# Raw Bass kernel for group norm, 1x1-conv q/k/v, column attention, output conv and residual, software-pipelined over all five engines with double-buffered samples

A Trainium2 kernel in raw Bass, reviewed for correctness before it was run.

## The reference

~~~python
import numpy as np
import jax
import jax.numpy as jnp
def _softmax(x, axis=-1):
    return jax.nn.softmax(x, axis=axis)
def _gelu(x):
    return jax.nn.gelu(x, approximate=True)
def _silu(x):
    return jax.nn.silu(x)
def _sigmoid(x):
    return jax.nn.sigmoid(x)
def _layernorm(x, axis=-1, eps=1e-5):
    m = jnp.mean(x, axis=axis, keepdims=True)
    v = jnp.var(x, axis=axis, keepdims=True)
    return (x - m) / jnp.sqrt(v + eps)
def _scatter_add(tgt, idx, src, axis=0):
    return tgt.at[idx].add(src)
def _segment_sum(src, seg, n):
    return jax.ops.segment_sum(src, seg, n)
kernel_name = 'mk_conv_preact_d1_conv_nchw128_236278'
def setup_inputs(seed: int = 0):
    np.random.seed(seed)
    _w = jnp.asarray
    def _rec_inputs():
        import jax
        import jax.numpy as jnp
        _gk = jax.random.key(seed)
        x = -0.000125 + 0.9999 * jax.random.normal(jax.random.fold_in(_gk, 1), (16, 128, 256, 64), jnp.float32)
        return x
    x = _rec_inputs()
    def _L0_conv_setup():
        import jax, jax.numpy as jnp
        import numpy as np
        def _conv1x1_relu(x, w, b):
            y = jnp.einsum('oc,bchw->bohw', w, x) + b[None, :, None, None]
            return jax.nn.relu(y)
        key = jax.random.key(seed)
        ks = jax.random.split(key, 9)
        B, C, H, W = (16, 128, 256, 64)
        s = 1.0 / np.sqrt(C)
        return {'rep': jax.random.normal(ks[0], (B, C, H, W), jnp.float32), 'wq': jax.random.normal(ks[1], (C, C), jnp.float32) * s, 'bq': jax.random.normal(ks[2], (C,), jnp.float32) * 0.02, 'wk': jax.random.normal(ks[3], (C, C), jnp.float32) * s, 'bk': jax.random.normal(ks[4], (C,), jnp.float32) * 0.02, 'wv': jax.random.normal(ks[5], (C, C), jnp.float32) * s, 'bv': jax.random.normal(ks[6], (C,), jnp.float32) * 0.02, 'wfc': jax.random.normal(ks[7], (C, C), jnp.float32) * s, 'bfc': jax.random.normal(ks[8], (C,), jnp.float32) * 0.02}
    _L0_conv_all = _L0_conv_setup()
    _L0_conv_in = {k: v for k, v in _L0_conv_all.items() if k in ('wq', 'bq', 'wk', 'bk', 'wv', 'bv', 'wfc', 'bfc', )}
    del _L0_conv_all
    return {
        "x": x,
        "L0_conv_wq": _L0_conv_in["wq"],
        "L0_conv_bq": _L0_conv_in["bq"],
        "L0_conv_wk": _L0_conv_in["wk"],
        "L0_conv_bk": _L0_conv_in["bk"],
        "L0_conv_wv": _L0_conv_in["wv"],
        "L0_conv_bv": _L0_conv_in["bv"],
        "L0_conv_wfc": _L0_conv_in["wfc"],
        "L0_conv_bfc": _L0_conv_in["bfc"],
    }
def reference(x, L0_conv_wq, L0_conv_bq, L0_conv_wk, L0_conv_bk, L0_conv_wv, L0_conv_bv, L0_conv_wfc, L0_conv_bfc):
    import jax
    import jax.numpy as jnp
    def _L0_conv_ref(rep, wq, bq, wk, bk, wv, bv, wfc, bfc):
        import jax, jax.numpy as jnp
        import numpy as np
        def _conv1x1_relu(x, w, b):
            y = jnp.einsum('oc,bchw->bohw', w, x) + b[None, :, None, None]
            return jax.nn.relu(y)
        C = rep.shape[1]
        q = _conv1x1_relu(rep, wq, bq).transpose(0, 3, 2, 1)
        k = _conv1x1_relu(rep, wk, bk).transpose(0, 3, 2, 1)
        v = _conv1x1_relu(rep, wv, bv).transpose(0, 3, 2, 1)
        attn = jnp.einsum('bwhc,bwgc->bwhg', q, k) / jnp.sqrt(jnp.asarray(C, q.dtype))
        attn = jax.nn.softmax(attn, axis=-1)
        out = jnp.einsum('bwhg,bwgc->bwhc', attn, v)
        out = out.transpose(0, 3, 2, 1)
        return _conv1x1_relu(out, wfc, bfc)
    def _gn(v, G=32, eps=1e-5):
        B_, C_, H_, W_ = v.shape
        g = v.reshape(B_, G, C_ // G, H_, W_)
        m = jnp.mean(g, axis=(2, 3, 4), keepdims=True)
        s = jnp.var(g, axis=(2, 3, 4), keepdims=True)
        return ((g - m) / jnp.sqrt(s + eps)).reshape(v.shape)
    def _ln_c(v, eps=1e-6):
        m = jnp.mean(v, axis=1, keepdims=True)
        s = jnp.var(v, axis=1, keepdims=True)
        return (v - m) / jnp.sqrt(s + eps)
    def _ln_t(v, eps=1e-5):
        m = jnp.mean(v, axis=-1, keepdims=True)
        s = jnp.var(v, axis=-1, keepdims=True)
        return (v - m) / jnp.sqrt(s + eps)
    def _to_tokens(v):
        B_, C_, H_, W_ = v.shape
        return v.reshape(B_, C_, H_ * W_).transpose(0, 2, 1)
    def _from_tokens(t, like):
        B_, C_, H_, W_ = like.shape
        return t.transpose(0, 2, 1).reshape(B_, C_, H_, W_)
    x = x + _L0_conv_ref(_gn(x), L0_conv_wq, L0_conv_bq, L0_conv_wk, L0_conv_bk, L0_conv_wv, L0_conv_bv, L0_conv_wfc, L0_conv_bfc)
    return x
_drawn_inputs = setup_inputs
def setup_inputs(seed=0):
    import zlib
    import numpy as np
    out = dict(_drawn_inputs(seed))
    spreads = {}
    factors = {'L0_conv_wq': 3.861,
     'L0_conv_bq': 8.0,
     'L0_conv_wk': 3.132,
     'L0_conv_bk': 8.0,
     'L0_conv_bv': 7.481,
     'L0_conv_bfc': 3.952}
    for name, (base, spread) in spreads.items():
        noise = np.random.default_rng([zlib.crc32(name.encode()), seed]).standard_normal(out[name].shape)
        drawn = base * np.exp(spread * noise) if base else spread * noise
        out[name] = jnp.asarray(drawn.astype(out[name].dtype))
    for name, factor in factors.items():
        out[name] = (out[name] * factor).astype(out[name].dtype)
    return out
~~~

## The kernel

A first version; none has passed the check yet.

The kernel keeps two whole samples in SBUF and walks 512 column pairs through a pipeline spread over PE, ACT, DVE, Pool and the SP DMA queue, ordered by hand-written semaphores. Group-norm statistics for the next sample are measured while the current one is processed. The projections and scores use three-term fp16 hi/lo products, and the value bias is folded in as `max(vx, -bv)` with `bv` added back after attention. Sample loads and stores are split into eight chunks, each with its own `loaded` and `stored` semaphore, and samples 0 and 1 are prefetched at the start.

~~~python
from contextlib import ExitStack
import concourse.bass as bass
from concourse import mybir
F32 = mybir.dt.float32
F16 = mybir.dt.float16
ALU = mybir.AluOpType
ACT = mybir.ActivationFunctionType
AX = mybir.AxisListType
PAIR = 2
CHUNKS = 8
LEAD = 3
GROUPS = 32
EPS = 1e-5
def build(nc, x, wq, bq, wk, bk, wv, bv, wfc, bfc, out):
    B, C, H, W = x.shape
    PAIRS = W // PAIR
    N = B * PAIRS
    HW = H * W
    COLS = PAIR * H
    HALVES = H // 128
    GC = C // GROUPS
    CHUNK = HW // CHUNKS
    PIECE = 512
    PIECES = HW // PIECE
    PER_CHUNK = CHUNK // PIECE
    SCALE = float(C) ** -0.5
    assert C == 128 and H == 256 and COLS == 512 and B % 2 == 0 and PAIRS == 32
    x_dram = x.rearrange("b c h w -> b c (h w)")
    out_dram = out.rearrange("b c h w -> b c (h w)")
    with ExitStack() as ctx:
        def sb(name, shape, dt=F32):
            return ctx.enter_context(nc.sbuf_tensor(name, shape, dt))
        def bank(name):
            return ctx.enter_context(nc.psum_tensor(name, [128, 512], F32))
        def sem(name):
            return ctx.enter_context(nc.semaphore(name))
        X = [sb(f"x_sample{n}", [C, HW]) for n in range(2)]
        Xhw = [t[:, :].rearrange("c (h w) -> c h w", w=W) for t in X]
        xn = [sb(f"xn{n}", [C, COLS]) for n in range(2)]
        x_hi = [sb(f"x_hi{n}", [C, COLS], F16) for n in range(2)]
        x_lo = [sb(f"x_lo{n}", [C, COLS], F16) for n in range(2)]
        q32, k32 = sb("q32", [C, COLS]), sb("k32", [C, COLS])
        q_hi, q_lo = sb("q_hi", [C, COLS], F16), sb("q_lo", [C, COLS], F16)
        k_hi, k_lo = sb("k_hi", [C, COLS], F16), sb("k_lo", [C, COLS], F16)
        v_sb = [sb(f"v{n}", [128, PAIR, HALVES, C]) for n in range(2)]
        probs = [[sb(f"probs{n}_w{w}", [128, HALVES, H]) for w in range(PAIR)] for n in range(2)]
        probsT = [sb(f"probsT_w{w}", [128, HALVES, H]) for w in range(PAIR)]
        negmax = [sb(f"negmax_w{w}", [128, HALVES]) for w in range(PAIR)]
        sums = [sb(f"sums_w{w}", [128, HALVES]) for w in range(PAIR)]
        rsum = [sb(f"rsum_w{w}", [128, HALVES]) for w in range(PAIR)]
        o_hi, o_lo = sb("o_hi", [C, COLS], F16), sb("o_lo", [C, COLS], F16)
        y = sb("y", [C, COLS])
        ident = sb("ident", [128, 128])
        w_raw = sb("w_raw", [128, 4, C])
        wT_hi, wT_lo = sb("wT_hi", [C, 4, C], F16), sb("wT_lo", [C, 4, C], F16)
        b_raw = sb("b_raw", [C, 4])
        bq_scaled = sb("bq_scaled", [C, 1])
        bv_row = sb("bv_row", [1, C])
        minus_one = sb("minus_one", [1, 128])
        neg_bv = sb("neg_bv", [128, PAIR * HALVES, C])
        pieces = sb("pieces", [C, PIECES, 6])
        stat = sb("stat", [C, 32])
        statT, spreadT = sb("statT", [C, 32]), sb("spreadT", [C, 32])
        groupT = sb("groupT", [C, 32 // GC])
        group = sb("group", [C, 32])
        group_sq = sb("group_sq", [C, 32])
        var_eps = sb("var_eps", [C, 1])
        minus_half = sb("minus_half", [C, 1])
        mean_g = sb("mean_g", [C, 1])
        rstd_g = sb("rstd_g", [C, 1])
        q_ps, k_ps, vf_ps, o_ps = bank("q_ps"), bank("k_ps"), bank("vf_ps"), bank("o_ps")
        s_ps = [bank(f"s_ps{w}") for w in range(PAIR)]
        t_ps = [bank(f"t_ps{w}") for w in range(PAIR)]
        params_in = sem("params_in")
        loaded = [sem(f"loaded{c}") for c in range(CHUNKS)]
        stored = [sem(f"stored{c}") for c in range(CHUNKS)]
        ident_done, wT_in_psum, wT_split, setup_vec = sem("ident_done"), sem("wT_in_psum"), sem("wT_split"), sem("setup_vec")
        xn_done, x_hi_done, x_lo_done = sem("xn_done"), sem("x_hi_done"), sem("x_lo_done")
        q_in_psum, k_in_psum, v_in_psum = sem("q_in_psum"), sem("k_in_psum"), sem("v_in_psum")
        q32_done, k32_done, v_done = sem("q32_done"), sem("k32_done"), sem("v_done")
        q_hi_done, q_lo_done, k_hi_done, k_lo_done = sem("q_hi_done"), sem("q_lo_done"), sem("k_hi_done"), sem("k_lo_done")
        s_in_psum = [sem(f"s_in_psum_w{w}") for w in range(PAIR)]
        max_done = [sem(f"max_done_w{w}") for w in range(PAIR)]
        exp_done = [sem(f"exp_done_w{w}") for w in range(PAIR)]
        rsum_done = [sem(f"rsum_done_w{w}") for w in range(PAIR)]
        probs_done = [sem(f"probs_done_w{w}") for w in range(PAIR)]
        t_in_psum = [sem(f"t_in_psum_w{w}") for w in range(PAIR)]
        probsT_done = [sem(f"probsT_done_w{w}") for w in range(PAIR)]
        o_in_psum, o_hi_done, o_lo_done = sem("o_in_psum"), sem("o_hi_done"), sem("o_lo_done")
        f_in_psum, y_done, res_done = sem("f_in_psum"), sem("y_done"), sem("res_done")
        stat_chain, var_done, rstd_done = sem("stat_chain"), sem("var_done"), sem("rstd_done")
        def live(j):
            return not isinstance(j, int) or 0 <= j < N
        def wait(eng, semaphore, value):
            if not isinstance(value, int) or value > 0:
                eng.wait_ge(semaphore, value)
        def steps(eng, step, first, last):
            lo, hi = max(first, LEAD), min(last, N - LEAD - 1)
            hi -= (hi - lo + 1) % 2
            for i in range(first, lo):
                step(i, i % 2)
            with_loop = hi >= lo
            if with_loop:
                with eng.Fori(lo, hi, 2) as i:
                    step(i, lo % 2)
                    step(i + 1, (lo + 1) % 2)
            for i in range(hi + 1 if with_loop else lo, last + 1):
                step(i, i % 2)
        block = ctx.enter_context(nc.Block())
        @block.sync
        def _(sp):
            for c in range(CHUNKS):
                sp.dma_start(X[0][:, c * CHUNK:(c + 1) * CHUNK],
                             x_dram[0, :, c * CHUNK:(c + 1) * CHUNK]).then_inc(loaded[c], 16)
                if c == 0:
                    for n, w_dram in enumerate((wq, wk, wv, wfc)):
                        sp.dma_start(w_raw[:, n, :], w_dram).then_inc(params_in, 16)
                    for n, b_dram in enumerate((bq, bk, bv, bfc)):
                        sp.dma_start(b_raw[:, n:n + 1], b_dram.rearrange("(c a) -> c a", a=1)).then_inc(params_in, 16)
                    sp.dma_start(bv_row[:, :], bv.rearrange("(a c) -> a c", a=1)).then_inc(params_in, 16)
            for c in range(CHUNKS):
                sp.dma_start(X[1][:, c * CHUNK:(c + 1) * CHUNK],
                             x_dram[1, :, c * CHUNK:(c + 1) * CHUNK]).then_inc(loaded[c], 16)
            def store(s, buf):
                sp.wait_ge(res_done, (s + 1) * PAIRS)
                for c in range(CHUNKS):
                    sp.dma_start(out_dram[s, :, c * CHUNK:(c + 1) * CHUNK],
                                 X[buf][:, c * CHUNK:(c + 1) * CHUNK]).then_inc(stored[c], 16)
            def load(s, buf):
                for c in range(CHUNKS):
                    sp.wait_ge(stored[c], (s - 1) * 16)
                    sp.dma_start(X[buf][:, c * CHUNK:(c + 1) * CHUNK],
                                 x_dram[s, :, c * CHUNK:(c + 1) * CHUNK]).then_inc(loaded[c], 16)
            with sp.Fori(0, B - 3, 2) as s:
                for buf in range(2):
                    store(s + buf, buf)
                    load(s + buf + 2, buf)
            for s in (B - 2, B - 1):
                store(s, s % 2)
            for c in range(CHUNKS):
                sp.wait_ge(stored[c], B * 16)
        @block.tensor
        def _(pe):
            def product(psum, pairs):
                for n, (stationary, moving) in enumerate(pairs):
                    last = nc.tensor.matmul(psum, stationary, moving, start=(n == 0), stop=(n == len(pairs) - 1))
                return last
            def step(i, par):
                nxt = 1 - par
                if live(i):
                    wait(pe, x_lo_done, i + 1)
                    wait(pe, x_hi_done, i + 1)
                    wait(pe, y_done, i - 2)
                    wait(pe, v_done, i)
                    for t in range(PAIR * HALVES):
                        tok = slice(t * 128, (t + 1) * 128)
                        last = product(vf_ps[:, t * C:(t + 1) * C],
                                       [(x_hi[par][:, tok], wT_hi[:, 2, :]), (x_hi[par][:, tok], wT_lo[:, 2, :]),
                                        (x_lo[par][:, tok], wT_hi[:, 2, :])])
                    last.then_inc(v_in_psum, 1)
                    wait(pe, q_hi_done, i + 1)
                    wait(pe, k_hi_done, i + 1)
                    wait(pe, k_lo_done, i + 1)
                    wait(pe, q_lo_done, i + 1)
                    for w in range(PAIR):
                        wait(pe, exp_done[w], i)
                        for a in range(HALVES):
                            rows = slice(w * H + a * 128, w * H + (a + 1) * 128)
                            keys = slice(w * H, (w + 1) * H)
                            last = product(s_ps[w][:, a * H:(a + 1) * H],
                                           [(q_hi[:, rows], k_hi[:, keys]), (q_hi[:, rows], k_lo[:, keys]),
                                            (q_lo[:, rows], k_hi[:, keys])])
                        last.then_inc(s_in_psum[w], 1)
                if live(i + 1):
                    wait(pe, x_hi_done, i + 2)
                    wait(pe, x_lo_done, i + 2)
                    for m, psum, read, ready in ((0, q_ps, q32_done, q_in_psum), (1, k_ps, k32_done, k_in_psum)):
                        wait(pe, read, i + 1)
                        product(psum[:, :], [(wT_hi[:, m, :], x_hi[nxt][:, :]), (wT_lo[:, m, :], x_hi[nxt][:, :]),
                                             (wT_hi[:, m, :], x_lo[nxt][:, :])]).then_inc(ready, 1)
                if live(i - 1):
                    for w in range(PAIR):
                        wait(pe, probs_done[w], i)
                        wait(pe, probsT_done[w], i - 1)
                        for a in range(HALVES):
                            for b in range(HALVES):
                                last = nc.tensor.transpose(t_ps[w][:, b * H + a * 128:b * H + (a + 1) * 128],
                                                           probs[nxt][w][:, a, b * 128:(b + 1) * 128], ident[:, :])
                        last.then_inc(t_in_psum[w], 1)
                if live(i - 2):
                    wait(pe, o_hi_done, i - 1)
                    wait(pe, o_lo_done, i - 1)
                    wait(pe, v_done, min(i + 1, N) if isinstance(i, int) else i + 1)
                    wait(pe, y_done, i - 2)
                    product(vf_ps[:, :], [(wT_hi[:, 3, :], o_hi[:, :]), (wT_lo[:, 3, :], o_hi[:, :]),
                                          (wT_hi[:, 3, :], o_lo[:, :])]).then_inc(f_in_psum, 1)
                if live(i - 1):
                    wait(pe, o_hi_done, i - 1)
                    wait(pe, o_lo_done, i - 1)
                    wait(pe, v_done, i)
                    for w in range(PAIR):
                        wait(pe, probsT_done[w], i)
                        last = product(o_ps[:, w * H:(w + 1) * H],
                                       [(v_sb[nxt][:, w, b, :], probsT[w][:, b, :]) for b in range(HALVES)])
                    last.then_inc(o_in_psum, 1)
            pe.wait_ge(ident_done, 2)
            pe.wait_ge(params_in, 9 * 16)
            for n in range(4):
                last = nc.tensor.transpose(q_ps[:, n * C:(n + 1) * C], w_raw[:, n, :], ident[:, :])
            last.then_inc(wT_in_psum, 1)
            pe.wait_ge(setup_vec, 1)
            nc.tensor.matmul(k_ps[:, 0:C], minus_one[:, :], bv_row[:, :], start=True, stop=True).then_inc(wT_in_psum, 1)
            pe.wait_ge(wT_split, 4)
            steps(pe, step, -1, N + 1)
        @block.scalar
        def _(act):
            def softmax_exp(j, par, w):
                wait(act, max_done[w], j + 1)
                wait(act, t_in_psum[w], j - 1)
                wait(act, probs_done[w], j)
                for a in range(HALVES):
                    last = nc.scalar.activation(probs[par][w][:, a, :], s_ps[w][:, a * H:(a + 1) * H], ACT.Exp,
                                                bias=negmax[w][:, a:a + 1], accum_out=sums[w][:, a:a + 1])
                last.then_inc(exp_done[w], 1)
            def step(i, par):
                nxt = 1 - par
                if live(i - 1):
                    softmax_exp(i - 1, nxt, 1)
                if live(i + 2):
                    wait(act, xn_done, i + 3)
                    wait(act, v_in_psum, i + 1)
                    nc.scalar.activation(x_hi[par][:, :], xn[par][:, :], ACT.Copy).then_inc(x_hi_done, 1)
                if live(i - 2):
                    wait(act, o_in_psum, i - 1)
                    wait(act, f_in_psum, i - 2)
                    wait(act, o_lo_done, i - 2)
                    nc.scalar.activation(o_hi[:, :], o_ps[:, :], ACT.Identity,
                                         bias=b_raw[:, 2:3]).then_inc(o_hi_done, 1)
                if live(i):
                    softmax_exp(i, par, 0)
                if live(i + 1):
                    wait(act, q_in_psum, i + 2)
                    wait(act, q_lo_done, i + 1)
                    nc.scalar.activation(q32[:, :], q_ps[:, :], ACT.Relu, bias=bq_scaled[:, :],
                                         scale=SCALE).then_inc(q32_done, 1)
                    wait(act, k_in_psum, i + 2)
                    wait(act, k_lo_done, i + 1)
                    nc.scalar.activation(k32[:, :], k_ps[:, :], ACT.Relu, bias=b_raw[:, 1:2]).then_inc(k32_done, 1)
                if live(i - 1):
                    wait(act, t_in_psum[0], i)
                    wait(act, o_in_psum, i - 1)
                    nc.scalar.activation(probsT[0][:, :, :], t_ps[0][:, :].rearrange("p (b h) -> p b h", h=H),
                                         ACT.Copy).then_inc(probsT_done[0], 1)
                if live(i + 1):
                    wait(act, q32_done, i + 2)
                    wait(act, s_in_psum[1], i + 1)
                    nc.scalar.activation(q_hi[:, :], q32[:, :], ACT.Copy).then_inc(q_hi_done, 1)
                if live(i - 2):
                    wait(act, f_in_psum, i - 1)
                    wait(act, res_done, i - 2)
                    nc.scalar.activation(y[:, :], vf_ps[:, :], ACT.Relu, bias=b_raw[:, 3:4]).then_inc(y_done, 1)
            act.wait_ge(params_in, 9 * 16)
            act.wait_ge(setup_vec, 2)
            steps(act, step, -2, N + 1)
        @block.gpsimd
        def _(pool):
            def rstd(s):
                pool.wait_ge(var_done, s + 1)
                nc.gpsimd.tensor_tensor(rstd_g[:, :], var_eps[:, :], minus_half[:, :], ALU.pow).then_inc(rstd_done, 1)
            def step(i, par):
                nxt = 1 - par
                if live(i - 1):
                    wait(pool, rsum_done[1], i)
                    for a in range(HALVES):
                        last = nc.gpsimd.tensor_scalar(probs[nxt][1][:, a, :], probs[nxt][1][:, a, :],
                                                       rsum[1][:, a:a + 1], 1.0, ALU.mult, ALU.mult)
                    last.then_inc(probs_done[1], 1)
                if live(i + 2):
                    wait(pool, x_hi_done, i + 3)
                    nc.gpsimd.tensor_tensor(x_lo[par][:, :], xn[par][:, :], x_hi[par][:, :],
                                            ALU.subtract).then_inc(x_lo_done, 1)
                if live(i + 1):
                    wait(pool, k_hi_done, i + 2)
                    nc.gpsimd.tensor_tensor(k_lo[:, :], k32[:, :], k_hi[:, :], ALU.subtract).then_inc(k_lo_done, 1)
                    wait(pool, q_hi_done, i + 2)
                    nc.gpsimd.tensor_tensor(q_lo[:, :], q32[:, :], q_hi[:, :], ALU.subtract).then_inc(q_lo_done, 1)
            nc.gpsimd.memset(ident[:, :], 0.0).then_inc(ident_done, 1)
            pool.wait_ge(ident_done, 1)
            nc.gpsimd.affine_select(out=ident[:, :], in_=ident[:, :], compare_op=ALU.not_equal, fill=1.0, base=0,
                                    pattern=[[-1, 128]], channel_multiplier=1).then_inc(ident_done, 1)
            pool.wait_ge(setup_vec, 1)
            rstd(0)
            steps(pool, step, -2, PAIRS - LEAD - 1)
            with pool.Fori(1, B) as s:
                rstd(s)
                with pool.Fori(0, PAIRS - 1, 2) as p:
                    step(s * PAIRS + p - LEAD, 1)
                    step(s * PAIRS + p - LEAD + 1, 0)
            for i in range(N - LEAD, N + 1):
                step(i, i % 2)
        @block.vector
        def _(dve):
            def measure(s, buf, n):
                return nc.vector.bn_stats(pieces[:, n, :], X[buf][:, bass.ds(n * PIECE, PIECE)])
            def chained(s, n, instruction):
                instruction.then_inc(stat_chain, 1)
                dve.wait_ge(stat_chain, s * CHAIN + n)
            CHAIN = 12
            def spread(s, n, source, result):
                chained(s, n, nc.vector.transpose(statT[:, :], source))
                chained(s, n + 1, nc.vector.tensor_reduce(groupT[:, :], statT[:, :].rearrange("p (g c) -> p g c", c=GC),
                                                          AX.X, ALU.add))
                chained(s, n + 2, nc.vector.tensor_scalar(
                    spreadT[:, :].rearrange("p (g c) -> p g c", c=GC),
                    groupT[:, :].rearrange("p (g a) -> p g a", a=1).to_broadcast([C, 32 // GC, GC]),
                    1.0 / GC, None, ALU.mult))
                chained(s, n + 3, nc.vector.transpose(result, spreadT[:, :]))
            def finish_statistics(s):
                chained(s, 1, nc.vector.bn_aggr(stat[:, 0:2], pieces[:, :, :].rearrange("p n k -> p (n k)")))
                spread(s, 2, stat[:, :], group[:, :])
                chained(s, 6, nc.vector.tensor_tensor(stat[:, 2:3], stat[:, 0:1], group[:, 0:1], ALU.subtract))
                chained(s, 7, nc.vector.tensor_tensor(stat[:, 3:4], stat[:, 2:3], stat[:, 2:3], ALU.mult))
                spread(s, 8, stat[:, :], group_sq[:, :])
                chained(s, 12, nc.vector.tensor_copy(mean_g[:, :], group[:, 0:1]))
                nc.vector.tensor_scalar(var_eps[:, :], group[:, 1:2], group_sq[:, 3:4], EPS,
                                        ALU.add, ALU.add).then_inc(var_done, 1)
            def step(i, par, buf, p, measured=()):
                nxt = 1 - par
                static = isinstance(p, int)
                if live(i):
                    wait(dve, v_in_psum, i + 1)
                    wait(dve, o_in_psum, i - 1)
                    nc.vector.tensor_tensor(v_sb[par][:, :, :, :].rearrange("p w b c -> p (w b c)"), vf_ps[:, :],
                                            neg_bv[:, :, :].rearrange("p n c -> p (n c)"),
                                            ALU.max).then_inc(v_done, 1)
                    for w in range(PAIR):
                        wait(dve, s_in_psum[w], i + 1)
                        wait(dve, exp_done[w], i)
                        nc.vector.tensor_reduce(negmax[w][:, :], s_ps[w][:, :].rearrange("p (a g) -> p a g", g=H),
                                                AX.X, ALU.max, negate=True).then_inc(max_done[w], 1)
                if live(i - 1):
                    wait(dve, exp_done[1], i)
                    wait(dve, probs_done[1], i - 1)
                    nc.vector.reciprocal(rsum[1][:, :], sums[1][:, :]).then_inc(rsum_done[1], 1)
                if live(i - 2):
                    wait(dve, o_hi_done, i - 1)
                    wait(dve, f_in_psum, i - 2)
                    nc.vector.scalar_tensor_tensor(o_lo[:, :], o_ps[:, :], b_raw[:, 2:3], o_hi[:, :],
                                                   ALU.add, ALU.subtract).then_inc(o_lo_done, 1)
                if live(i + LEAD):
                    ahead = static and p + LEAD >= PAIRS
                    col = (p + LEAD - PAIRS if ahead else p + LEAD) * PAIR
                    wait(dve, x_lo_done, i + 2)
                    nc.vector.tensor_scalar(xn[nxt][:, :].rearrange("c (w h) -> c h w", h=H),
                                            Xhw[1 - buf if ahead else buf][:, :, bass.ds(col, PAIR)],
                                            mean_g[:, :], rstd_g[:, :], ALU.subtract, ALU.mult).then_inc(xn_done, 1)
                if live(i + 1):
                    wait(dve, k32_done, i + 2)
                    wait(dve, s_in_psum[1], i + 1)
                    nc.vector.tensor_copy(k_hi[:, :], k32[:, :]).then_inc(k_hi_done, 1)
                if live(i - 1):
                    wait(dve, t_in_psum[1], i)
                    wait(dve, o_in_psum, i - 1)
                    nc.vector.tensor_copy(probsT[1][:, :, :], t_ps[1][:, :].rearrange("p (b h) -> p b h", h=H)
                                          ).then_inc(probsT_done[1], 1)
                if live(i - 3):
                    behind = static and p < 3
                    col = (p - 3 + PAIRS if behind else p - 3) * PAIR
                    place = Xhw[1 - buf if behind else buf][:, :, bass.ds(col, PAIR)]
                    wait(dve, y_done, i - 2)
                    nc.vector.tensor_tensor(place, place, y[:, :].rearrange("c (w h) -> c h w", h=H),
                                            ALU.add).then_inc(res_done, 1)
                for n, chunk_wait in measured:
                    if chunk_wait is not None:
                        dve.wait_ge(*chunk_wait)
                    measure(None, 1 - buf, n)
                if live(i):
                    wait(dve, exp_done[0], i + 1)
                    nc.vector.reciprocal(rsum[0][:, :], sums[0][:, :]).then_inc(rsum_done[0], 1)
                    wait(dve, rsum_done[0], i + 1)
                    for a in range(HALVES):
                        last = nc.vector.tensor_scalar(probs[par][0][:, a, :], probs[par][0][:, a, :],
                                                       rsum[0][:, a:a + 1], None, ALU.mult)
                    last.then_inc(probs_done[0], 1)
            def sample(s, buf, last):
                base = s * PAIRS
                for p in range(0, 3):
                    step(base + p, p % 2, buf, p)
                one, two = range(3, 23), range(23, 29)
                if last:
                    with dve.Fori(3, 28, 2) as p:
                        step(base + p, 1, buf, p)
                        step(base + p + 1, 0, buf, p + 1)
                else:
                    n = 0
                    for chunk in range(len(one) // PER_CHUNK):
                        dve.wait_ge(loaded[chunk], (s + 2) * 16)
                        p0 = one[0] + chunk * PER_CHUNK
                        with dve.Fori(p0, p0 + PER_CHUNK - 1, 2) as p:
                            step(base + p, 1, buf, p, [(p - 3, None)])
                            step(base + p + 1, 0, buf, p + 1, [(p - 2, None)])
                        n += PER_CHUNK
                    for chunk in range(n // PER_CHUNK, CHUNKS):
                        dve.wait_ge(loaded[chunk], (s + 2) * 16)
                        for p in (two[0] + 2 * (chunk - n // PER_CHUNK), two[0] + 2 * (chunk - n // PER_CHUNK) + 1):
                            k = n + 2 * (p - two[0])
                            step(base + p, p % 2, buf, p, [(k, None), (k + 1, None)])
                    finish_statistics(s + 1)
                for p in range(29, 32):
                    if last:
                        step(N - PAIRS + p, p % 2, buf, p)
                    else:
                        if p == PAIRS - LEAD:
                            dve.wait_ge(rstd_done, s + 2)
                        step(base + p, p % 2, buf, p)
            nc.vector.memset(minus_one[:, :], -1.0)
            nc.vector.memset(stat[:, :], 0.0)
            nc.vector.memset(minus_half[:, :], -0.5).then_inc(setup_vec, 1)
            dve.wait_ge(params_in, 9 * 16)
            dve.wait_ge(setup_vec, 1)
            nc.vector.tensor_scalar(bq_scaled[:, :], b_raw[:, 0:1], SCALE, None, ALU.mult).then_inc(setup_vec, 1)
            dve.wait_ge(wT_in_psum, 2)
            nc.vector.tensor_copy(wT_hi[:, :, :].rearrange("p n c -> p (n c)"), q_ps[:, :]).then_inc(wT_split, 1)
            nc.vector.tensor_copy(neg_bv[:, 0, :], k_ps[:, 0:C]).then_inc(wT_split, 1)
            dve.wait_ge(wT_split, 2)
            nc.vector.tensor_tensor(wT_lo[:, :, :].rearrange("p n c -> p (n c)"), q_ps[:, :],
                                    wT_hi[:, :, :].rearrange("p n c -> p (n c)"), ALU.subtract).then_inc(wT_split, 1)
            for n in range(1, PAIR * HALVES):
                last = nc.vector.tensor_copy(neg_bv[:, n, :], neg_bv[:, 0, :])
            last.then_inc(wT_split, 1)
            for chunk in range(CHUNKS):
                dve.wait_ge(loaded[chunk], 16)
                for n in range(chunk * PER_CHUNK, (chunk + 1) * PER_CHUNK):
                    last = measure(0, 0, n)
            last.then_inc(setup_vec, 1)
            dve.wait_ge(setup_vec, 3)
            finish_statistics(0)
            dve.wait_ge(rstd_done, 1)
            for i in range(-LEAD, 0):
                step(i, i % 2, 0, i)
            sample(0, 0, False)
            with dve.Fori(1, B - 2, 2) as s:
                sample(s, 1, False)
                sample(s + 1, 0, False)
            sample(B - 1, 1, True)
            for i in range(N, N + 3):
                step(i, i % 2, 0, i - N)
_INS = ["x", "L0_conv_wq", "L0_conv_bq", "L0_conv_wk", "L0_conv_bk", "L0_conv_wv", "L0_conv_bv",
        "L0_conv_wfc", "L0_conv_bfc"]
def kernel(**inputs):
    import numpy as np
    import concourse.bacc as bacc
    from concourse.bass_utils import run_bass_kernel_spmd
    nc = bacc.Bacc("TRN2", target_bir_lowering=False, num_devices=1)
    arrays, args = {}, []
    for name in _INS:
        a = np.ascontiguousarray(inputs[name])
        arrays[f"in_{name}"] = a
        args.append(nc.dram_tensor(f"in_{name}", a.shape, mybir.dt.from_np(a.dtype), kind="ExternalInput").ap())
    shape = inputs["x"].shape
    out = nc.dram_tensor("out_x", shape, F32, kind="ExternalOutput").ap()
    build(nc, *args, out)
    r = run_bass_kernel_spmd(nc, [arrays], core_ids=[0])
    return r.results[0]["out_x"]
~~~

## The check

The check is the build for the chip, then a run in the instruction-level simulator with its race detector on. The run must end, and the outputs must be finite and agree with the reference within bounds. The ways it can end:

A. it passes
B. a data race: two accesses to the same memory (SBUF, PSUM or DRAM) that nothing orders, a PSUM bank conflict among them
C. a semaphore race: a wait that different increments can meet, or an increment or clear that is not ordered with a wait and can change what the wait sees
D. deadlock or hang: instructions wait on each other for ever, whether the build finds the cycle, the simulator stops, or the run times out
E. NaN or inf turns up in an output or on the way
F. wrong values: finite, but they differ from the reference by more than the check allows
G. a read of memory that was never written or still holds another tile's data, or an access out of bounds
H. the build refuses the kernel: no space, an operand or instruction that the hardware rules do not allow, or a check of the builder such as low-precision accumulation
I. the chip stops the program with an error

## The review, before the run

**Space.** `X` takes 128 KiB per partition and everything else about 45 KiB, which fits. Eight PSUM tensors use exactly eight banks. About 57 semaphores are used.

**Loops.** Each `Fori(lo, hi, 2)` ends at `hi-1` and also runs its `+1` step. PE covers -1..513, ACT -2..513, DVE -3..514 and Pool -2..512. Parities agree, since `base` is a multiple of 32 and looped `p` starts odd.

**Deadlock.** Steady step i was traced.
- V(i) needs `y_done` >= i-2, from ACT step i-1.
- S(i) for w=1 needs `exp_done[1]` >= i, from the start of ACT step i, whose inputs come from step i-1.
- F(i-2) needs `o_hi`, `o_lo` and `v_done` from step i.
- A8 needs `res_done` >= i-2, from DVE step i.
- The tail uses `min(i + 1, N)`.
- Pool runs `rstd(s + 1)` after step base+28, and DVE waits for it before p=29.

No cycle was found.

**PSUM.**
- `vf_ps` alternates V and F behind `v_done` and `y_done`.
- `o_ps` is read by ACT, then by DVE behind `o_hi_done`. PE rewrites it only after `o_lo_done`.
- `s_ps` is read by DVE, then by ACT through `max_done`, and is rewritten after `exp_done`.
- Groups sharing a bank run one after another, so each start flag clears only finished groups.

**SBUF reuse.**
- `xn` is reused behind `x_lo_done` >= i+2, and `x_hi` behind `v_in_psum` >= i+1.
- `q_hi` and `k_hi` are reused behind `s_in_psum[1]`, and `v_sb` behind `o_in_psum` >= i-1.
- `probs` is reused behind `t_in_psum`, `probsT` behind `o_in_psum`, and `y` behind `res_done`.
- Same-engine reads after writes wait through `stat_chain`, `rsum_done[0]`, `q32_done`, `wT_split`, `ident_done` or `setup_vec`.
- `neg_bv` reaches DVE step 0 through PE's `wT_split` >= 4 and `v_in_psum`.

**Statistics.** Pieces 0..19 are measured at p=3..22 and 20..31 at p=23..28. Each chunk is waited for first. Group variance is the mean channel variance plus the mean squared deviation, which is right.

**Numerics.** Dropping lo*lo is harmless. `relu(SCALE*q + SCALE*bq)` is correct, and softmax rows sum to 1, so adding `bv` afterwards is exact.

**DMA semaphores.** `params_in` is waited for only at its total, 9*16. `stored[c]` is waited for before each reload, and at the end only at its total. From sample 2 on, `load` is issued after `res_done` shows that DVE has consumed the previous `loaded` value.

The opening is different. SP issues eight DMAs for `X[0]` with `.then_inc(loaded[c], 16)`. With no wait between, it then issues eight more for `X[1]` on the same `loaded[c]`.

DVE then runs `dve.wait_ge(loaded[chunk], 16)` and reads `X[0]` with `measure(0, 0, n)`. Two increments of 16 are outstanding on one semaphore, and the wait asks for half the total. It can be met by sample 0's chunk, by sample 1's chunk, or by part of each.

Sharing the SP queue does not close this. The Trainium skill's page "DMA: Bandwidth & Descriptors" says that completion is not FIFO per issuing engine. It also says that two in-flight DMAs on one semaphore can satisfy the first wait before the first transfer has fully landed.

In practice chunk c of sample 1 is queued eight chunks behind, so the simulated values would likely be right. A detector that asks which increment meets a wait can still object. Waiting for `loaded[c]` >= 16 on SP before the second DMA, or one semaphore set per buffer, would order it.

**Least trusted place:** the unguarded prefetch of `X[1]` on `loaded[c]`. It is safe only if the detector treats DMAs on one queue as completing in order.

**Smaller doubts:** `ALU.pow` in a Pool `tensor_tensor`, the flattened `bn_aggr` input, and register-indexed `pieces[:, n, :]`.

Chances: A 0.30, B 0.07, C 0.50, D 0.03, E 0.01, F 0.03, G 0.01, H 0.05, I 0.00.

Forecast: C.

## The result

The version failed with a semaphore race.

~~~text
SemaphoreRace: DVE (I-1324) waits for semaphore $102 loaded1 >= 16, which can be met by SP (I-62) (incremented it to 16) and also by SP (I-70) (incremented it to 32): on hardware the wait may pass after either.
~~~

## The repair

A later version passed the same check. Against the failing version:

~~~diff
--- before.py
+++ after.py
@@ -72,7 +72,7 @@
         s_ps = [bank(f"s_ps{w}") for w in range(PAIR)]
         t_ps = [bank(f"t_ps{w}") for w in range(PAIR)]
         params_in = sem("params_in")
-        loaded = [sem(f"loaded{c}") for c in range(CHUNKS)]
+        loaded = [[sem(f"loaded{n}_{c}") for c in range(CHUNKS)] for n in range(2)]
         stored = [sem(f"stored{c}") for c in range(CHUNKS)]
         ident_done, wT_in_psum, wT_split, setup_vec = sem("ident_done"), sem("wT_in_psum"), sem("wT_split"), sem("setup_vec")
         xn_done, x_hi_done, x_lo_done = sem("xn_done"), sem("x_hi_done"), sem("x_lo_done")
@@ -111,7 +111,7 @@
         def _(sp):
             for c in range(CHUNKS):
                 sp.dma_start(X[0][:, c * CHUNK:(c + 1) * CHUNK],
-                             x_dram[0, :, c * CHUNK:(c + 1) * CHUNK]).then_inc(loaded[c], 16)
+                             x_dram[0, :, c * CHUNK:(c + 1) * CHUNK]).then_inc(loaded[0][c], 16)
                 if c == 0:
                     for n, w_dram in enumerate((wq, wk, wv, wfc)):
                         sp.dma_start(w_raw[:, n, :], w_dram).then_inc(params_in, 16)
@@ -120,7 +120,7 @@
                     sp.dma_start(bv_row[:, :], bv.rearrange("(a c) -> a c", a=1)).then_inc(params_in, 16)
             for c in range(CHUNKS):
                 sp.dma_start(X[1][:, c * CHUNK:(c + 1) * CHUNK],
-                             x_dram[1, :, c * CHUNK:(c + 1) * CHUNK]).then_inc(loaded[c], 16)
+                             x_dram[1, :, c * CHUNK:(c + 1) * CHUNK]).then_inc(loaded[1][c], 16)
             def store(s, buf):
                 sp.wait_ge(res_done, (s + 1) * PAIRS)
                 for c in range(CHUNKS):
@@ -130,7 +130,7 @@
                 for c in range(CHUNKS):
                     sp.wait_ge(stored[c], (s - 1) * 16)
                     sp.dma_start(X[buf][:, c * CHUNK:(c + 1) * CHUNK],
-                                 x_dram[s, :, c * CHUNK:(c + 1) * CHUNK]).then_inc(loaded[c], 16)
+                                 x_dram[s, :, c * CHUNK:(c + 1) * CHUNK]).then_inc(loaded[buf][c], 16)
             with sp.Fori(0, B - 3, 2) as s:
                 for buf in range(2):
                     store(s + buf, buf)
@@ -270,6 +270,7 @@
             def step(i, par):
                 nxt = 1 - par
                 if live(i - 1):
+                    wait(pool, exp_done[1], i)
                     wait(pool, rsum_done[1], i)
                     for a in range(HALVES):
                         last = nc.gpsimd.tensor_scalar(probs[nxt][1][:, a, :], probs[nxt][1][:, a, :],
@@ -382,32 +383,32 @@
                         last = nc.vector.tensor_scalar(probs[par][0][:, a, :], probs[par][0][:, a, :],
                                                        rsum[0][:, a:a + 1], None, ALU.mult)
                     last.then_inc(probs_done[0], 1)
-            def sample(s, buf, last):
+            def sample(s, buf, loads):
                 base = s * PAIRS
                 for p in range(0, 3):
                     step(base + p, p % 2, buf, p)
                 one, two = range(3, 23), range(23, 29)
-                if last:
+                if loads is None:
                     with dve.Fori(3, 28, 2) as p:
                         step(base + p, 1, buf, p)
                         step(base + p + 1, 0, buf, p + 1)
                 else:
                     n = 0
                     for chunk in range(len(one) // PER_CHUNK):
-                        dve.wait_ge(loaded[chunk], (s + 2) * 16)
+                        dve.wait_ge(loaded[1 - buf][chunk], loads * 16)
                         p0 = one[0] + chunk * PER_CHUNK
                         with dve.Fori(p0, p0 + PER_CHUNK - 1, 2) as p:
                             step(base + p, 1, buf, p, [(p - 3, None)])
                             step(base + p + 1, 0, buf, p + 1, [(p - 2, None)])
                         n += PER_CHUNK
                     for chunk in range(n // PER_CHUNK, CHUNKS):
-                        dve.wait_ge(loaded[chunk], (s + 2) * 16)
+                        dve.wait_ge(loaded[1 - buf][chunk], loads * 16)
                         for p in (two[0] + 2 * (chunk - n // PER_CHUNK), two[0] + 2 * (chunk - n // PER_CHUNK) + 1):
                             k = n + 2 * (p - two[0])
                             step(base + p, p % 2, buf, p, [(k, None), (k + 1, None)])
                     finish_statistics(s + 1)
                 for p in range(29, 32):
-                    if last:
+                    if loads is None:
                         step(N - PAIRS + p, p % 2, buf, p)
                     else:
                         if p == PAIRS - LEAD:
@@ -429,7 +430,7 @@
                 last = nc.vector.tensor_copy(neg_bv[:, n, :], neg_bv[:, 0, :])
             last.then_inc(wT_split, 1)
             for chunk in range(CHUNKS):
-                dve.wait_ge(loaded[chunk], 16)
+                dve.wait_ge(loaded[0][chunk], 16)
                 for n in range(chunk * PER_CHUNK, (chunk + 1) * PER_CHUNK):
                     last = measure(0, 0, n)
             last.then_inc(setup_vec, 1)
@@ -438,11 +439,11 @@
             dve.wait_ge(rstd_done, 1)
             for i in range(-LEAD, 0):
                 step(i, i % 2, 0, i)
-            sample(0, 0, False)
-            with dve.Fori(1, B - 2, 2) as s:
-                sample(s, 1, False)
-                sample(s + 1, 0, False)
-            sample(B - 1, 1, True)
+            sample(0, 0, 1)
+            with dve.Fori(1, B // 2) as r:
+                sample(2 * r - 1, 1, r + 1)
+                sample(2 * r, 0, r + 1)
+            sample(B - 1, 1, None)
             for i in range(N, N + 3):
                 step(i, i % 2, 0, i - N)
 _INS = ["x", "L0_conv_wq", "L0_conv_bq", "L0_conv_wk", "L0_conv_bk", "L0_conv_wv", "L0_conv_bv",
~~~

## Which parts matter

Each of these was run through the same check:

- only the part of the repair at lines 273 to 385 (from `wait(pool, rsum_done[1], i)`) of the failing version: failed with a semaphore race, as before
- the repair without its part at lines 390 to 397 (from `if last:`) of the failing version: deadlocked ("DeadlockException: Deadlock detected! / simulate(): machine quiescent with 6 timeline(s) still parked — deadlock: /   core 0 I-1244: parked on SemWait { wait: SyncWait { sync_type: semaphore, id: 163, ant_name: Some("var_done"), wait_mode: sem_ge_reg, wait_value: None, wait_reg: Some("Pool_tmp_1241") }, receive_overhead_ns: 35 }")
- the repair without its part at lines 404 to 410 (from `dve.wait_ge(loaded[chunk], (s + 2) * 16)`) of the failing version: was refused by the build ("IndexError: list index out of range /   line 463, in kernel: build(nc, *args, out) /   line 302, in build: @block.vector")

## Why

**The fault.** SP opens with eight loads of sample 0, each ending in `x_dram[0, :, c * CHUNK:(c + 1) * CHUNK]).then_inc(loaded[c], 16)`. Only the nine parameter loads are interleaved after the first.

With no wait in between, SP then issues eight loads of sample 1, ending in `x_dram[1, :, c * CHUNK:(c + 1) * CHUNK]).then_inc(loaded[c], 16)`. The two loads of chunk c fill different buffers but raise the same semaphore.

DVE measures sample 0 behind `dve.wait_ge(loaded[chunk], 16)`. Two increments of 16 may be outstanding, so the semaphore can end at 32 while the wait asks for 16. The value 16 does not say which buffer has arrived.

**The message.** It names exactly this pair on `loaded1`: I-62 brings it to 16 and I-70 to 32. From chunk 1 of `X[0]`, six more loads bring SP to chunk 7, the next is chunk 0 of `X[1]`, and the eighth is chunk 1 of `X[1]`. That matches the distance between 62 and 70. The waiter asks for the constant 16, which is the opening measuring loop.

**Why only the opening.** `sample(0, 0, False)` waits for (0 + 2) * 16 = 32, which needs both loads. Sample 2's load follows `sp.wait_ge(res_done, (s + 1) * PAIRS)`. The 32nd `res_done` comes at DVE step 34, p = 2 of sample 1, after every earlier `loaded` wait. Later loads follow the same pattern.

**The cure.** `loaded` becomes one set of semaphores per buffer, and the three SP increments choose the set by buffer. The opening wait becomes `dve.wait_ge(loaded[0][chunk], 16)`, and only a load into `X[0]` can meet it. The next increment of that semaphore is sample 2's, already ordered behind DVE's progress. This supplies the missing order; it does not merely quiet the check.

The wait values had to follow. Each set now counts every second sample, so `(s + 2) * 16` becomes `loads * 16`. The loop over `r` still runs seven trips and passes `r + 1` for samples 2r - 1 and 2r. For example, sample 2r is the (r + 1)th load into buffer 0.

**The partial runs.**
- The part at lines 273 to 385 is the new `wait(pool, exp_done[1], i)` plus the renamed parameter of `sample`. Alone, it left the race.
- Without the part at 390 to 397, `if last:` stays although the parameter is now `loads`. By Python's scoping, `last` is then the enclosing function's variable, an instruction object, presumably true. Every sample then skips the measuring branch and its `finish_statistics(s + 1)`. In code order, DVE passes the place where it should raise `var_done` and comes to its wait for `rstd_done`. Pool waits in `rstd(s)` for a `var_done` that is never issued. This fits the printed deadlock, which is a product of the half-applied edit.
- Without the part at 404 to 410, the second chunk loop starts at chunk 20 / 4 = 5. `loaded[5]` is out of range in a list of two, hence the `IndexError`.

Neither of the last two failures is the original race. They show that these two parts cannot be left out of this repair.

**Not settled.** The Pool wait looks redundant by reading: DVE waits for `exp_done[1]` before it raises `rsum_done[1]`, and Pool waits for that. The repair without it alone was not run, so whether the detector needed it is open. The evidence also does not show why `loaded1` rather than `loaded0` was reported.

## On a chip

It could do harm: the Trainium skill's page "DMA: Bandwidth & Descriptors" says that completion is not in order per issuing engine, and that two transfers in flight on one semaphore were seen on trn2 to let a wait pass over stale partitions. Here `measure(0, 0, n)` would then read parts of `X[0]` that had not landed and spoil sample 0's statistics. The code makes this improbable, because one DMA engine would have to finish chunk c of `X[1]` before another finished chunk c of `X[0]`, a skew of eight 1 MiB loads, and no run above shows it.

## The review in hindsight

The review named the fault and its place. The deciding step was to treat the opening apart from the steady state: "Two increments of 16 are outstanding on one semaphore, and the wait asks for half the total." It first checked that later loads are ordered by `res_done`, and so did not extend that safety to the prefetch. It also refused to count the shared SP queue as an order.

The tool's message confirms the step: one wait for 16, one increment to 16 and another to 32. One of its two suggested fixes, a semaphore set per buffer, is what the repair does.

The remaining 0.30 for a pass rested on whether the detector assumes that DMAs on one queue finish in order; the result shows that it did not accept that here. No real flaw is visible in the argument.

## What to carry to other kernels

When loads are prefetched into two buffers, check the prologue separately: a semaphore that is safe in the steady state may have two increments outstanding before the first wait. For each DMA wait, add up every increment that may have been issued by then; if the sum exceeds the awaited value, the wait may not show that the intended transfer has landed. The Trainium skill's page "DMA: Bandwidth & Descriptors" advises one semaphore per in-flight slot, not one per stream. When a semaphore is split this way, the wait values, loop counters and every branch on a renamed parameter must change together; the deadlocked and refused partial repairs show what a missed branch and a missed index did here.
